# A change to a kernel

A Trainium2 kernel in Tile for eight cores. Each change is traced through the code before it is run; then its result is given, and at the end why.

## The inputs

From the reference program:

~~~python
kernel_name = 'mk_seq_preln_d1_jaxref_r4_1f2186'
~~~

The reference program's inputs, by name, type and shape, before any split over the cores:

~~~text
L0_attn_x: bfloat16 [1, 4096, 512]
L0_attn_A_log: bfloat16 [512, 16]
L0_attn_D: bfloat16 [512]
L0_attn_x_proj_w: bfloat16 [160, 512]
L0_attn_dt_proj_w: bfloat16 [512, 128]
L0_attn_dt_proj_b: bfloat16 [512]
L0_ffn_router_logits: bfloat16 [512, 8]
L0_ffn_gating_einsum: bfloat16 [8, 2, 512, 512]
L0_ffn_linear: bfloat16 [8, 512, 512]
L0_ffn_per_expert_scale: bfloat16 [8]
L0_ffn_router_scale: bfloat16 [512]
~~~

## The kernel

This version passes the check below.

~~~python
import concourse.tile as tile
import concourse.bass as bass
from concourse import mybir
F32 = mybir.dt.float32
BF = mybir.dt.bfloat16
OP = mybir.AluOpType
AF = mybir.ActivationFunctionType
AX = mybir.AxisListType
ET = mybir.EngineType
G = [list(range(8))]
MESH = ("core_a", "core_b", "hbm")
CH = [128, 128, 128, 128]
NC = len(CH)
WARM = 14
BASE = [8 * sum(CH[:c]) for c in range(NC)]
def input_shard_spec():
    return {
        "L0_attn_A_log": (MESH, None),
        "L0_ffn_gating_einsum": (MESH, None, None, None),
    }
def kernel(tc, ins, outs):
    nc = tc.nc
    x = ins["L0_attn_x"]
    out = outs[0]
    pid = nc.sync.partition_id()
    dld = [nc.dram_tensor(f"dld{c}", [64, 8, n], F32) for c, n in enumerate(CH)]
    bcd = [nc.dram_tensor(f"bcd{c}", [32, 8, n], F32) for c, n in enumerate(CH)]
    rud = [nc.dram_tensor(f"rud{c}", [128, 8, n], BF) for c, n in enumerate(CH)]
    yrd = [nc.dram_tensor(f"yrd{c}", [n, 8, 64], F32) for c, n in enumerate(CH[:-1])]
    ogd = [nc.dram_tensor(f"ogd{c}", [n, 8, 512], BF) for c, n in enumerate(CH)]
    with tc.sbuf_pool(name="w", bufs=1) as W, tc.sbuf_pool(name="sc", bufs=2) as A:
        early_cm = tc.sbuf_pool(name="early", bufs=1)
        E = early_cm.__enter__()
        xbs = {}
        wx = E.tile([128, 512], BF, name="wx")
        wbc = E.tile([32, 512], BF, name="wbc")
        wdt = E.tile([128, 4, 128], BF, name="wdt")
        bt = W.tile([8, 2, 64], BF, name="bt")
        gl = E.tile([128, 8, 512], BF, name="gl")
        dbc = W.tile([128, 512], BF, name="dbc")
        alog = E.tile([8, 128], BF, name="alog")
        rw = E.tile([128, 4, 8], BF, name="rw")
        rs = E.tile([4, 128], BF, name="rs")
        pes = W.tile([128, 8], BF, name="pes")
        def ldx(c):
            n = CH[c]
            xbs[c] = A.tile([128, 512], BF, name="xb")
            nc.sync.dma_start(out=xbs[c][0:n], in_=x[0, bass.ds(pid * n + BASE[c], n), :])
        nc.scalar.dma_start(out=wx[:], in_=ins["L0_attn_x_proj_w"][0:128, :])
        nc.scalar.dma_start(out=alog[:], in_=ins["L0_attn_A_log"].rearrange("(j d) n -> j (d n)", j=8))
        nc.scalar.dma_start(out=wdt[:], in_=ins["L0_attn_dt_proj_w"].rearrange("(a p) r -> p a r", p=128))
        ldx(0)
        nc.sync.dma_start(out=wbc[:], in_=ins["L0_attn_x_proj_w"][128:160, :])
        for k in range(2):
            nc.sync.dma_start(out=bt[:, k, :], in_=ins["L0_attn_dt_proj_b"].rearrange("(s d) -> s d", s=8))
        nc.sync.dma_start(out=gl[:], in_=ins["L0_ffn_gating_einsum"][0].rearrange("g (a p) f -> p (g a) f", p=128))
        nc.sync.dma_start(out=dbc[:], in_=ins["L0_attn_D"][:].partition_broadcast(128))
        ldx(1)
        nc.sync.dma_start(out=rw[:], in_=ins["L0_ffn_router_logits"].rearrange("(a p) e -> p a e", p=128))
        nc.sync.dma_start(out=rs[:], in_=ins["L0_ffn_router_scale"].rearrange("(a p) -> a p", p=128))
        nc.sync.dma_start(out=pes[:], in_=ins["L0_ffn_per_expert_scale"][:].partition_broadcast(128))
        nhalf = W.tile([128, 1], F32, name="nhalf")
        idb = W.tile([128, 128], BF, name="idb")
        idf = W.tile([128, 128], F32, name="idf")
        seld = W.tile([128, 8, 128], BF, name="seld")
        idd = W.tile([128, 2, 128], BF, name="idd")
        sel32 = W.tile([128, 4, 32], F32, name="sel32")
        nc.vector.memset(nhalf[:], -0.5)
        kw = dict(allow_small_or_imprecise_dtypes=True)
        it = E.tile([128, 128], F32, name="it")
        it3 = E.tile([128, 8, 8, 16], BF, name="it3")
        it2 = E.tile([128, 2, 2, 64], F32, name="it2")
        it5 = E.tile([128, 4, 32], F32, name="it5")
        t1 = E.tile([128, 1024], BF, name="t1")
        t2 = E.tile([128, 128], F32, name="t2")
        pre = W.tile([128, 1], F32, name="pre")
        def consts1():
            nc.scalar.activation(pre[:], nhalf[:], AF.Softplus)
            nc.gpsimd.iota(it[:], pattern=[[-1, 128]], base=0, channel_multiplier=1, **kw)
            nc.gpsimd.iota(it3[:], pattern=[[-8, 8], [-1, 8], [0, 16]], base=0, channel_multiplier=1, **kw)
            nc.gpsimd.iota(it2[:], pattern=[[-64, 2], [0, 2], [-1, 64]], base=0, channel_multiplier=1, **kw)
            nc.gpsimd.iota(it5[:], pattern=[[128, 4], [-16, 32]], base=0, channel_multiplier=1, **kw)
            nc.vector.tensor_scalar(idf[:], it[:], 0.0, None, OP.is_equal)
            nc.vector.tensor_copy(idb[:], idf[:])
        def consts2():
            i3 = it3[:].rearrange("p a b c -> p (a b c)")
            nc.vector.tensor_scalar(t1[:], i3, 0.0, None, OP.is_equal)
            nc.vector.scalar_tensor_tensor(seld[:].rearrange("p a b -> p (a b)"), i3, 64.0, t1[:], OP.is_equal, OP.add)
            nc.vector.tensor_scalar(idd[:], it2[:].rearrange("p a b c -> p a (b c)"), 0.0, None, OP.is_equal)
            i5 = it5[:].rearrange("p a b -> p (a b)")
            nc.vector.tensor_scalar(t2[:], i5, 0.0, None, OP.is_ge)
            nc.vector.scalar_tensor_tensor(sel32[:].rearrange("p a b -> p (a b)"), i5, 15.0, t2[:], OP.is_le, OP.mult)
        wxT = W.tile([128, 4, 128], BF, name="wxT")
        wbcT = W.tile([128, 4, 32], BF, name="wbcT")
        wdtT = W.tile([128, 8, 2, 64], BF, name="wdtT")
        asc = W.tile([128, 8], F32, name="asc")
        rwf = W.tile([128, 4, 8], F32, name="rwf")
        wg = W.tile([128, 8, 4, 1024], BF, name="wg")
        hlast = W.tile([128, 8], F32, name="hlast")
        rec0 = E.tile([128, 8, 2 * CH[0]], BF, name="rec0")
        yrl = W.tile([128, 8, 64], F32, name="yrl")
        shared = [d[:] for d in dld + bcd + rud + yrd + ogd] + [wg[:].rearrange("p r a h -> p (r a h)"), rec0[:].rearrange("p a b -> p (a b)"), yrl[:].rearrange("p a b -> p (a b)")]
        cc_cm = tc.collective(replica_groups=G, shared_outs=shared, sems=5 * NC + 4)
        cc = cc_cm.__enter__()
        sems = list(cc.sems)
        def exchange(dst, src, **kw):
            sem = sems.pop()
            inc = cc.remote_dma_broadcast_einops(dst, src, remote_sem=sem, **kw)
            cc.wait_inc(sem, inc, acquire=[dst])
        A2A = dict(rearrange="R P S F -> S P R F")
        AG = dict(repeat="R p f -> S p R f")
        with tc.psum_pool(name="qps", bufs=1) as Q:
            def bank(tag, shape, dt=F32):
                return Q.tile(shape, dt, name=tag, bufs=2 if tag == "gp" else 1)
            xds, recus, BCs = {}, {}, {}
            sent = set()
            def prologue(c):
                n = CH[c]
                def ps(shape, dt=F32):
                    return bank("tk", shape, dt)
                st = A.tile([128, 6], F32, name="st")
                mv = A.tile([128, 2], F32, name="mv")
                rstd = A.tile([128, 1], F32, name="rstd")
                xc = xbs[c][0:n]
                nc.vector.bn_stats(st[0:n], xc)
                nc.vector.bn_aggr(mv[0:n], st[0:n])
                nc.vector.tensor_scalar(rstd[0:n], mv[0:n, 1:2], 1e-5, None, OP.add)
                yield
                nc.gpsimd.tensor_tensor(rstd[0:n], rstd[0:n], nhalf[0:n], OP.pow)
                yield
                yield "dve"
                u = A.tile([128, 512], F32, name="u", bufs=1)
                uh = A.tile([128, 512], BF, name="uh", bufs=1)
                ul = A.tile([128, 512], BF, name="ul", bufs=1)
                nc.vector.tensor_scalar(u[0:n], xc, mv[0:n, 0:1], rstd[0:n], OP.subtract, OP.mult)
                yield
                nc.scalar.copy(uh[0:n], u[0:n])
                yield
                uT = A.tile([128, 4, 2, n], BF, name="uT", bufs=1)
                def tr(k, src):
                    tp = ps([128, 4, n], BF)
                    for a in range(4):
                        nc.tensor.transpose(tp[:, a, :], src[0:n, a * 128:(a + 1) * 128], idb[0:n, 0:n])
                    return tp
                yield "tk"
                tp = tr(0, uh)
                yield
                nc.scalar.copy(uT[:, :, 0, :], tp[:])
                rel()
                yield "dve"
                nc.vector.tensor_sub(ul[0:n], u[0:n], uh[0:n])
                yield "tk"
                tp = tr(1, ul)
                yield
                nc.scalar.copy(uT[:, :, 1, :], tp[:])
                rel()
                xd = A.tile([128, 512], F32, name="xd", bufs=3)
                nc.gpsimd.tensor_mul(xd[0:n], u[0:n], dbc[0:n])
                yield
                nc.gpsimd.tensor_add(xd[0:n], xd[0:n], xc)
                xds[c] = xd
                def proj(dst, w):
                    for k in range(2):
                        for a in range(4):
                            nc.tensor.matmul(dst[:], w[:, a, :], uT[:, a, k, :], start=(a + k == 0), stop=(a + k == 4))
                yield "tk"
                ps_r = ps([128, n])
                proj(ps_r, wxT)
                yield
                drh = A.tile([128, n], BF, name="drh", bufs=1)
                drl = A.tile([128, n], BF, name="drl", bufs=1)
                nc.scalar.copy(drh[:], ps_r[:])
                yield "dve"
                nc.vector.tensor_sub(drl[:], ps_r[:], drh[:])
                rel()
                yield "tk"
                ps_b = ps([32, n])
                proj(ps_b, wbcT)
                yield
                paybc = A.tile([32, n], F32, name="paybc", bufs=1)
                nc.scalar.copy(paybc[:], ps_b[:])
                rel()
                yield
                exchange(bcd[c][:], paybc[:], **AG)
                sp = A.tile([128, 8, n], F32, name="sp", bufs=1)
                payu = A.tile([128, 8, n], BF, name="payu", bufs=1)
                for hf in range(2):
                    yield "tk"
                    yield "pre"
                    p = ps([128, 4, n])
                    for i in range(4):
                        s = 4 * hf + i
                        nc.tensor.matmul(p[:, i, :], bt[:].rearrange("p a b -> p (a b)"), idb[0:8, s:s + 1].broadcast_to([8, n]), start=True, stop=False)
                        lw = wdtT[:, s].rearrange("p a b -> p (a b)")
                        nc.tensor.matmul(p[:, i, :], lw, drh[:], start=False, stop=False)
                        nc.tensor.matmul(p[:, i, :], lw, drl[:], start=False, stop=True)
                    yield "exp"
                    nc.scalar.activation(sp[:, 4 * hf:4 * hf + 4, :], p[:], AF.Softplus)
                    rel()
                for hf in range(2):
                    yield "tk"
                    pu = ps([128, 4, n])
                    for i in range(4):
                        s = 4 * hf + i
                        for k in range(2):
                            nc.tensor.matmul(pu[:, i, :], idd[:, s % 2, :], uT[:, s // 2, k, :], start=(k == 0), stop=(k == 1))
                    sl = slice(4 * hf, 4 * hf + 4)
                    yield "dve"
                    nc.vector.tensor_mul(payu[0:64, sl, :], sp[0:64, sl, :], pu[0:64])
                    nc.vector.tensor_mul(sp[64:128, sl, :], sp[64:128, sl, :], pu[64:128])
                    rel()
                    yield
                    nc.scalar.copy(payu[64:128, sl, :], sp[64:128, sl, :])
                    if hf == 0:
                        exchange(dld[c][:], sp[0:64], **A2A)
                for hf in range(2):
                    sl = slice(4 * hf, 4 * hf + 4)
                    yield "dve"
                    nc.vector.tensor_sub(payu[64:128, sl, :], sp[64:128, sl, :], payu[64:128, sl, :])
                yield
                exchange(rud[c][:], payu[:], **A2A)
                sent.add(c)
            def pro01(c, extra):
                n = CH[c]
                t_u0, t_u1, t_r, t_p0, t_p1, t_d0, t_d1, t_b = (
                    ("gp", "gp", "up", "tk", "up", "gp", "gp", "tk") if c == 0 else ("y", "acc", "y", "du", "du", "y", "acc", "y"))
                st = A.tile([128, 6], F32, name="st")
                mv = A.tile([128, 2], F32, name="mv")
                rstd = A.tile([128, 1], F32, name="rstd")
                xc = xbs[c][0:n]
                nc.vector.bn_stats(st[0:n], xc)
                nc.vector.bn_aggr(mv[0:n], st[0:n])
                nc.vector.tensor_scalar(rstd[0:n], mv[0:n, 1:2], 1e-5, None, OP.add)
                yield
                nc.gpsimd.tensor_tensor(rstd[0:n], rstd[0:n], nhalf[0:n], OP.pow)
                yield
                u = A.tile([128, 512], F32, name="u" if c == 0 else "u2", bufs=1)
                uh = A.tile([128, 512], BF, name="uh" if c == 0 else "ob", bufs=1)
                ul = A.tile([128, 512], BF, name="ul" if c == 0 else "u2b", bufs=1 if c == 0 else 2)
                nc.vector.tensor_scalar(u[0:n], xc, mv[0:n, 0:1], rstd[0:n], OP.subtract, OP.mult)
                yield
                nc.scalar.copy(uh[0:n], u[0:n])
                yield
                uT = A.tile([128, 4, 2, n], BF, name="uT" if c == 0 else "yt", bufs=1)
                def tr(tag, src):
                    tp = bank(tag, [128, 4, n], BF)
                    for a in range(4):
                        nc.tensor.transpose(tp[:, a, :], src[0:n, a * 128:(a + 1) * 128], idb[0:n, 0:n])
                    return tp
                tp0 = tr(t_u0, uh)
                nc.vector.tensor_sub(ul[0:n], u[0:n], uh[0:n])
                extra()
                yield
                nc.scalar.copy(uT[:, :, 0, :], tp0[:])
                tp1 = tr(t_u1, ul)
                yield
                nc.vector.tensor_copy(uT[:, :, 1, :], tp1[:])
                yield
                def proj(dst, w):
                    for k in range(2):
                        for a in range(4):
                            nc.tensor.matmul(dst[:], w[:, a, :], uT[:, a, k, :], start=(a + k == 0), stop=(a + k == 4))
                ps_r = bank(t_r, [128, n])
                proj(ps_r, wxT)
                yield
                drh = A.tile([128, n], BF, name="drh", bufs=1) if c == 0 else A.tile([128, n], BF, name="ge")
                drl = A.tile([128, n], BF, name="drl", bufs=1) if c == 0 else A.tile([128, n], BF, name="ub")
                nc.scalar.copy(drh[:], ps_r[:])
                def pum(pu, hf):
                    for i in range(4):
                        s = 4 * hf + i
                        for k in range(2):
                            nc.tensor.matmul(pu[:, i, :], idd[:, s % 2, :], uT[:, s // 2, k, :], start=(k == 0), stop=(k == 1))
                def dt(tag, hf):
                    p = bank(tag, [128, 4, n])
                    for i in range(4):
                        s = 4 * hf + i
                        nc.tensor.matmul(p[:, i, :], bt[:].rearrange("p a b -> p (a b)"), idb[0:8, s:s + 1].broadcast_to([8, n]), start=True, stop=False)
                        lw = wdtT[:, s].rearrange("p a b -> p (a b)")
                        nc.tensor.matmul(p[:, i, :], lw, drh[:], start=False, stop=False)
                        nc.tensor.matmul(p[:, i, :], lw, drl[:], start=False, stop=True)
                    return p
                sl = [slice(0, 4), slice(4, 8)]
                if c == 0:
                    pu = [bank(t_p0, [128, 4, n])[:], None]
                else:
                    pu2 = Q.tile([128, 8, n], F32, name="du")
                    pu = [pu2[:, 0:4, :], pu2[:, 4:8, :]]
                pum(pu[0], 0)
                yield
                nc.vector.tensor_sub(drl[:], ps_r[:], drh[:])
                yield
                d0 = dt(t_d0, 0)
                yield
                sp = A.tile([128, 8, n], F32, name="sp", bufs=1) if c == 0 else A.tile([128, 8, n], F32, name="Y", bufs=3)
                du = A.tile([128, 8, n], F32, name="Y", bufs=3)
                pay = A.tile([128, 8, 2, n], BF, name="X", bufs=5)
                d1 = dt(t_d1, 1)
                nc.scalar.activation(sp[:, sl[0], :], d0[:], AF.Softplus)
                yield
                if c == 0:
                    pu[1] = bank(t_p1, [128, 4, n])[:]
                pum(pu[1], 1)
                nc.vector.tensor_mul(du[:, sl[0], :], sp[:, sl[0], :], pu[0])
                if c == 0:
                    nc.scalar.copy(pay[:, sl[0], 0, :], sp[:, sl[0], :])
                nc.scalar.activation(sp[:, sl[1], :], d1[:], AF.Softplus)
                yield
                nc.scalar.copy(pay[:, sl[0], 1, :], du[:, sl[0], :])
                nc.vector.tensor_mul(du[:, sl[1], :], sp[:, sl[1], :], pu[1])
                if c == 0:
                    nc.gpsimd.tensor_sub(pay[64:128, sl[0], 0, :], sp[64:128, sl[0], :], pay[64:128, sl[0], 0, :])
                    nc.scalar.copy(pay[:, sl[1], 0, :], sp[:, sl[1], :])
                ps_b = bank(t_b, [32, n])
                proj(ps_b, wbcT)
                yield
                nc.scalar.copy(pay[:, sl[1], 1, :], du[:, sl[1], :])
                nc.vector.tensor_sub(pay[64:128, sl[0], 1, :], du[64:128, sl[0], :], pay[64:128, sl[0], 1, :])
                paybc = A.tile([32, n], F32, name="paybc", bufs=1) if c == 0 else A.tile([32, n], F32, name="ac")
                nc.vector.tensor_copy(paybc[:], ps_b[:])
                if c == 0:
                    nc.gpsimd.tensor_sub(pay[64:128, sl[1], 0, :], sp[64:128, sl[1], :], pay[64:128, sl[1], 0, :])
                yield
                nc.vector.tensor_sub(pay[64:128, sl[1], 1, :], du[64:128, sl[1], :], pay[64:128, sl[1], 1, :])
                exchange(bcd[c][:], paybc[:], **AG)
                yield
                if c == 0:
                    exchange(rec0[:], pay[:].rearrange("p s k t -> p s (k t)"), **A2A)
                else:
                    exchange(dld[c][:], sp[0:64], **A2A)
                    exchange(rud[c][:], pay[:, :, 1, :], **A2A)
                sent.add(c)
                yield
                xd = A.tile([128, 512], F32, name="xd", bufs=3)
                nc.gpsimd.tensor_mul(xd[0:n], u[0:n], dbc[0:n])
                nc.gpsimd.tensor_add(xd[0:n], xd[0:n], xc)
                xds[c] = xd
            def ldbc(c):
                T = 8 * CH[c]
                r = []
                if c:
                    recus[c] = A.tile([128, 8, CH[c]], BF, name="recu")
                    nc.sync.dma_start(out=recus[c][:], in_=rud[c][:])
                for k in range(2):
                    t = A.tile([128, T], F32, name="Bq" if k == 0 else "Cq")
                    nc.sync.dma_start(out=t[:], in_=bcd[c][16 * k:16 * k + 16].rearrange("p r t -> p (r t)").unsqueeze(0).broadcast_to([8, 16, T]))
                    r.append(t)
                BCs[c] = r
            sm = {}
            def wprep1():
                tq = Q.tile([128, 2048], BF, name="du")
                sm[0] = tq
                for a in range(4):
                    nc.tensor.transpose(tq[:, a * 128:(a + 1) * 128], wx[:, a * 128:(a + 1) * 128], idb[:])
                for a in range(4):
                    nc.tensor.transpose(tq[:, 512 + a * 128:512 + (a + 1) * 128], wdt[:, a, :], idb[:])
                for a in range(4):
                    nc.tensor.transpose(tq[:, 1024 + a * 32:1024 + (a + 1) * 32], wbc[:, a * 128:(a + 1) * 128], idb[0:32, 0:32])
                nc.tensor.transpose(tq[:, 1152:1160], alog[:], idb[0:8, 0:8])
            rsT = E.tile([128, 4], F32, name="rsT")
            alT = E.tile([128, 8], F32, name="alT")
            def wprep2():
                tq = sm[0]
                nc.scalar.copy(wxT[:].rearrange("p a b -> p (a b)"), tq[:, 0:512])
                for k in range(2):
                    nc.vector.tensor_copy(wdtT[:, :, k, :], tq[:, 512:1024].rearrange("p (s d) -> p s d", s=8))
                nc.vector.tensor_copy(wbcT[:].rearrange("p a b -> p (a b)"), tq[:, 1024:1152])
                nc.vector.tensor_copy(alT[:], tq[:, 1152:1160])
            def wprep3():
                tr_ = bank("tk", [128, 4], BF)
                nc.tensor.transpose(tr_[:], rs[:], idb[0:4, 0:4])
                nc.vector.tensor_scalar(rsT[:], tr_[:], float(512.0 ** -0.5), None, OP.mult)
                nc.scalar.activation(asc[:], alT[:], AF.Exp)
                nc.vector.tensor_scalar(asc[:], asc[:], -1.0, None, OP.mult)
                for a in range(4):
                    nc.vector.tensor_scalar(rwf[:, a, :], rw[:, a, :], rsT[:, a:a + 1], None, OP.mult)
            wgT = E.tile([128, 4, 1024], BF, name="wgT")
            def wgate(a):
                tpu = bank("gp", [128, 1024], BF)
                for m in range(8):
                    nc.tensor.transpose(tpu[:, m * 128:(m + 1) * 128], gl[:, m, a * 128:(a + 1) * 128], idb[:])
                nc.vector.tensor_copy(wgT[:, a, 0:512], tpu[:, 0:512])
                nc.scalar.copy(wgT[:, a, 512:1024], tpu[:, 512:1024])
            def wsend(a):
                exchange(wg[:, :, a, :], wgT[:, a, :], **AG)
            steps = [(c, j) for c in range(NC) for j in range(8)]
            X, Y, DU, DL, yps = {}, {}, {}, {}, {}
            def ld(s):
                if s >= len(steps):
                    return
                c, j = steps[s]
                T = 8 * CH[c]
                X[s] = A.tile([128, T], F32, name="X", bufs=5)
                if c == 0:
                    return
                nc.sync.dma_start(out=X[s][:], in_=dld[c][8 * j:8 * j + 8].rearrange("p r t -> p (r t)").unsqueeze(1).broadcast_to([8, 16, T]))
            def duB(s):
                if s >= len(steps):
                    return
                c, j = steps[s]
                n = CH[c]
                DU[s] = Q.tile([128, 8 * n], F32, name="du")
                if c == 0:
                    DL[s] = []
                    for g in range(2):
                        p = bank("gp", [128, 4 * n])
                        nc.tensor.matmul(p[:], seld[:, j, :], rec0[:, 4 * g:4 * g + 4, 0:n], start=True, stop=True)
                        DL[s].append(p)
                    for g in range(2):
                        nc.tensor.matmul(DU[s][:, g * 4 * n:(g + 1) * 4 * n], seld[:, j, :], rec0[:, 4 * g:4 * g + 4, n:2 * n], start=True, stop=True)
                    for g in range(2):
                        nc.scalar.activation(X[s][:, g * 4 * n:(g + 1) * 4 * n], DL[s][g][:], AF.Exp, scale=asc[:, j:j + 1])
                    return
                for g in range(2):
                    nc.tensor.matmul(DU[s][:, g * 4 * n:(g + 1) * 4 * n], seld[:, j, :], recus[c][:, 4 * g:4 * g + 4, :], start=True, stop=True)
            def ex(s):
                if s >= len(steps):
                    return
                c, j = steps[s]
                if c == 0:
                    return
                nc.scalar.activation(X[s][:], X[s][:], AF.Exp, scale=asc[:, j:j + 1])
            def db(s):
                if s >= len(steps):
                    return
                c, j = steps[s]
                Y[s] = A.tile([128, 8 * CH[c]], F32, name="Y", bufs=3)
                nc.vector.tensor_mul(Y[s][:], DU[s][:], BCs[c][0][:])
            def sc(s):
                c, j = steps[s]
                T = 8 * CH[c]
                nc.vector.tensor_tensor_scan(Y[s][:], X[s][:], Y[s][:], 0.0 if c == 0 else hlast[:, j:j + 1], OP.mult, OP.add)
            def hl(s):
                if s < 0:
                    return
                c, j = steps[s]
                T = 8 * CH[c]
                if c < NC - 1:
                    nc.scalar.copy(hlast[:, j:j + 1], Y[s][:, T - 1:T])
            def pm(s):
                c, j = steps[s]
                nc.gpsimd.tensor_mul(X[s][:], Y[s][:], BCs[c][1][:])
            def ns(s):
                if s < 0:
                    return
                c, j = steps[s]
                n = CH[c]
                if j == 0:
                    yps[c] = Q.tile([128, 2, 2 * n], F32, name="y")
                for g in range(4):
                    nc.tensor.matmul(yps[c][32 * g:32 * g + 32, j // 4, :], sel32[:, j % 4, :], X[s][:, g * 2 * n:(g + 1) * 2 * n],
                                     start=(j % 4 == 0), stop=(j % 4 == 3), tile_position=(0, 32 * g), skip_group_check=True)
            M = {}
            def post(c):
                n = CH[c]
                ysb = A.tile([128, 2, 2 * n], F32, name="u2T", bufs=1)
                nc.scalar.copy(ysb[:], yps[c][:])
                yield "tk"
                yT = bank("tk", [128, 2, 2, 128])
                for jh in range(2):
                    for tb in range(2):
                        nc.tensor.transpose(yT[0:n, jh, tb, :], ysb[:, jh, tb * n:(tb + 1) * n], idf[:])
                yield
                yt = A.tile([128, 8, 64], F32, name="yt", bufs=1)
                for jh in range(2):
                    nc.scalar.copy(yt[0:n, :, jh * 32:(jh + 1) * 32].rearrange("p (g t) c -> p t g c", t=2),
                                   yT[0:n, jh].rearrange("p t (g c) -> p t g c", g=4))
                rel()
                yield
                if c < NC - 1:
                    yr = A.tile([128, 8, 64], F32, name="yr", bufs=1)
                    exchange(yrd[c][:], yt[0:n], **A2A)
                    for _ in range(5):
                        yield
                    nc.sync.dma_start(out=yr[0:n], in_=yrd[c][:])
                    for _ in range(3):
                        yield
                else:
                    yr = yrl
                    exchange(yr[0:n], yt[0:n], **A2A)
                    for _ in range(4):
                        yield
                x1 = A.tile([128, 512], F32, name="x1")
                st = A.tile([128, 6], F32, name="st")
                mv = A.tile([128, 2], F32, name="mv")
                rstd = A.tile([128, 1], F32, name="rstd")
                r2 = A.tile([128, 1], F32, name="r2")
                yield "dve"
                nc.vector.tensor_add(x1[0:n], yr[0:n].rearrange("p a b -> p (a b)"), xds[c][0:n])
                nc.vector.bn_stats(st[0:n], x1[0:n])
                nc.vector.bn_aggr(mv[0:n], st[0:n])
                nc.vector.tensor_scalar(rstd[0:n], mv[0:n, 1:2], 1e-5, None, OP.add)
                yield
                nc.gpsimd.tensor_tensor(rstd[0:n], rstd[0:n], nhalf[0:n], OP.pow)
                yield
                yield "dve"
                u2 = A.tile([128, 512], F32, name="u2", bufs=1)
                nc.vector.tensor_scalar(u2[0:n], x1[0:n], mv[0:n, 0:1], rstd[0:n], OP.subtract, OP.mult)
                nc.vector.tensor_mul(r2[0:n], mv[0:n, 1:2], rstd[0:n])
                nc.vector.tensor_mul(r2[0:n], r2[0:n], rstd[0:n])
                nc.vector.tensor_scalar(r2[0:n], r2[0:n], 1e-6, None, OP.add)
                yield "tk"
                nc.gpsimd.tensor_tensor(r2[0:n], r2[0:n], nhalf[0:n], OP.pow)
                tps = bank("tk", [128, 4, n])
                for a in range(4):
                    nc.tensor.transpose(tps[:, a, :], u2[0:n, a * 128:(a + 1) * 128], idf[0:n, 0:n])
                yield
                u2T = A.tile([128, 4, n], F32, name="u2T", bufs=1)
                u2b = A.tile([128, 4, n], BF, name="u2b")
                nc.scalar.copy(u2T[:], tps[:])
                nc.scalar.copy(u2b[:], tps[:])
                rel()
                yield "tk"
                lps = bank("tk", [128, 8])
                for a in range(4):
                    nc.tensor.matmul(lps[0:n], u2T[:, a, :], rwf[:, a, :], start=(a == 0), stop=(a == 3))
                yield "dve"
                lg = A.tile([128, 16], F32, name="lg")
                mx = A.tile([128, 8], F32, name="mx")
                nm = A.tile([128, 1], F32, name="nm")
                rep = A.tile([128, 16], F32, name="rep")
                exx = A.tile([128, 8], F32, name="exx")
                wt = A.tile([128, 8], F32, name="wt")
                sm = A.tile([128, 1], F32, name="sm")
                nc.vector.memset(lg[0:n, 8:16], -3e38)
                nc.vector.tensor_scalar(lg[0:n, 0:8], lps[0:n], r2[0:n], None, OP.mult)
                rel()
                nc.vector.max(mx[0:n], lg[0:n, 0:8])
                nc.vector.tensor_scalar(nm[0:n], mx[0:n, 0:1], -1.0, None, OP.mult)
                nc.vector.memset(mx[0:n, 2:8], -3e38)
                nc.vector.match_replace(rep[0:n], mx[0:n], lg[0:n], 3e38)
                nc.vector.tensor_tensor(wt[0:n], rep[0:n, 0:8], lg[0:n, 0:8], OP.not_equal)
                yield "exp"
                nc.scalar.activation(exx[0:n], lg[0:n, 0:8], AF.Exp, bias=nm[0:n])
                yield
                yield "dve"
                nc.vector.tensor_mul(wt[0:n], wt[0:n], exx[0:n])
                nc.vector.reduce_sum(sm[0:n], wt[0:n], axis=AX.X)
                nc.vector.reciprocal(sm[0:n], sm[0:n])
                nc.vector.scalar_tensor_tensor(wt[0:n], wt[0:n], sm[0:n], pes[0:n], OP.mult, OP.mult)
                yield "tk"
                wtp = bank("tk", [8, n])
                nc.tensor.transpose(wtp[:], wt[0:n], idf[0:n, 0:n])
                yield
                wT = A.tile([8, n], BF, name="wT", bufs=1)
                nc.scalar.copy(wT[:], wtp[:])
                rel()
                wb = A.tile([128, 8, n], BF, name="wb")
                for hf in range(2):
                    yield "tk"
                    wbp = bank("tk", [128, 4, n])
                    for i in range(4):
                        e = 4 * hf + i
                        nc.tensor.matmul(wbp[:, i, :], idb[0:8, e:e + 1].broadcast_to([8, 128]), wT[:], start=True, stop=True)
                    yield
                    nc.scalar.copy(wb[:, 4 * hf:4 * hf + 4, :], wbp[:])
                    rel()
                    if hf == 0:
                        M[c] = dict(x1=x1, u2b=u2b, wb=wb)
                    experts.extend((c, e) for e in range(4 * hf, 4 * hf + 4))
            experts, GU, ACT_ = [], {}, {}
            def uw(k):
                c, e = k
                m = M[c]
                n = CH[c]
                t = A.tile([128, 4, n], BF, name="u2w", bufs=2)
                nc.gpsimd.tensor_mul(t[:], m["u2b"][:], m["wb"][:, e:e + 1, :].broadcast_to([128, 4, n]))
                m[e] = t
            def gu(k):
                c, e = k
                m = M[c]
                n = CH[c]
                gp = bank("gp", [128, 4, n])
                up = bank("up", [128, 4, n])
                for kk, (dst, src) in enumerate(((gp, m["u2b"]), (up, m[e]))):
                    if kk:
                        point()
                    for h in range(4):
                        for a in range(4):
                            o = kk * 512 + h * 128
                            nc.tensor.matmul(dst[:, h, :], wg[:, e, a, o:o + 128], src[:, a, :], start=(a == 0), stop=(a == 3))
                ub = A.tile([128, 4, n], BF, name="ub")
                nc.scalar.copy(ub[:], up[:])
                GU[k] = (gp, ub)
            def act(k):
                c, e = k
                n = CH[c]
                gp, ub = GU.pop(k)
                ge = A.tile([128, 4, n], BF, name="ge")
                nc.scalar.activation(ge[:], gp[:], AF.Gelu_apprx_tanh)
                ACT_[k] = (ge, ub)
            def mul(k):
                c, e = k
                n = CH[c]
                ge, ub = ACT_.pop(k)
                ac = A.tile([128, 4, n], BF, name="ac")
                nc.vector.tensor_mul(ac[:], ub[:], ge[:])
                ACT_[k] = ac
            def dn(k):
                c, e = k
                n = CH[c]
                ac = ACT_.pop(k)
                if e == 0:
                    M[c]["acc"] = Q.tile([128, 512], F32, name="acc")
                acc = M[c]["acc"]
                for h in range(4):
                    nc.tensor.matmul(acc[0:n], ac[:, h, :], lin[:, e, h, :], start=(e == 0 and h == 0), stop=(e == 7 and h == 3), skip_group_check=True)
                if e == 7:
                    tasks.append(fin(c))
            def fin(c):
                    n = CH[c]
                    acc = M[c]["acc"]
                    ob = A.tile([128, 512], BF, name="ob", bufs=1)
                    nc.vector.tensor_add(ob[0:n], acc[0:n], M[c]["x1"][0:n])
                    yield
                    exchange(ogd[c][:], ob[0:n], **AG)
                    for _ in range(6):
                        yield
                    nc.sync.dma_start(out=out[0, BASE[c]:BASE[c] + 8 * n, :].rearrange("(r p) f -> p r f", p=n), in_=ogd[c][:])
            lock, tasks, want, man_on = [None], [], {}, [False]
            def rel():
                lock[0] = None
            def point(*kinds):
                for t in list(tasks):
                    w = want.get(t)
                    if w == "tk":
                        if lock[0] is not None:
                            continue
                        lock[0] = t
                    elif w is not None and w not in kinds and scanning[0]:
                        continue
                    w = next(t, "end")
                    if w == "end":
                        tasks.remove(t)
                        want.pop(t, None)
                    else:
                        want[t] = w
            def later():
                for c in range(2, NC):
                    yield from prologue(c)
            man = tc.manual_schedule(engines={ET.PE, ET.Activation, ET.DVE, ET.Pool, ET.SP})
            man.__enter__()
            wu = A.tile([128, 512], BF, name="ac")
            nc.vector.memset(wu[:], 0.0)
            consts1()
            wps = bank("up", [128, 512])
            for _ in range(WARM):
                nc.tensor.matmul(wps[:], wu[:, 0:128], wu[:], start=True, stop=True)
            p0 = pro01(0, wprep2)
            p1 = pro01(1, lambda: None)
            next(p0)
            next(p0)
            next(p0)
            wprep1()
            consts2()
            LAG = 4
            for k in range(40):
                a = next(p0, "end")
                if k == 14:
                    ldbc(0)
                    for s in range(3):
                        ld(s)
                b = next(p1, "end") if k >= LAG else None
                if a == "end" and b == "end":
                    break
            wprep3()
            for c in range(2, NC):
                ldx(c)
            scanning = [True]
            ex(0)
            duB(0)
            db(0)
            for a in range(2):
                wgate(a)
                wsend(a)
            NS = len(steps)
            pend, cur = [], []
            for s in range(NS):
                even = s % 2 == 0
                c, j = steps[s]
                if s == 0:
                    tasks.append(later())
                if even:
                    pend, cur = cur, experts[:2]
                    del experts[:2]
                    for k in cur:
                        uw(k)
                    ex(s + 1)
                    if pend:
                        dn(pend[0])
                    point("pre")
                else:
                    if len(cur) > 1:
                        gu(cur[1])
                    point()
                    if cur:
                        act(cur[0])
                duB(s + 1)
                ns(s - 1)
                if j == 0 and c > 0:
                        tasks.insert(0, post(c - 1))
                point()
                sc(s)
                if even and len(pend) > 1:
                    mul(pend[1])
                hl(s - 1)
                pm(s)
                if even:
                    ex(s + 2)
                    point("dve", "exp")
                else:
                    point("dve")
                db(s + 1)
                if even:
                    if cur:
                        gu(cur[0])
                    point()
                else:
                    if len(pend) > 1:
                        dn(pend[1])
                    point()
                    if len(cur) > 1:
                        act(cur[1])
                    if cur:
                        mul(cur[0])
                point("dve")
                if s in (1, 3):
                    wsend(2 + s // 2)
                if s in (0, 2):
                    wgate(2 + s // 2)
                if s == 7:
                    early_cm.__exit__(None, None, None)
                    lin_cm = tc.sbuf_pool(name="lin", bufs=1, reuse_waits="tile")
                    L = lin_cm.__enter__()
                    lin = L.tile([128, 8, 4, 512], BF, name="lin")
                if 7 <= s <= 14:
                    e = s - 7
                    nc.sync.dma_start(out=lin[:, e], in_=ins["L0_ffn_linear"][e].rearrange("(a p) f -> p a f", p=128))
                if j == 4 and c + 1 < NC:
                    assert c + 1 in sent, c
                    ldbc(c + 1)
                ld(s + 3)
            scanning[0] = False
            hl(NS - 1)
            ns(NS - 1)
            tasks.append(post(NC - 1))
            if len(cur) > 1:
                mul(cur[1])
            prev = cur
            while experts or prev or tasks:
                if experts:
                    k = experts.pop(0)
                    if k[1] not in M[k[0]]:
                        uw(k)
                    gu(k)
                    if experts:
                        uw(experts[0])
                    point()
                    act(k)
                    mul(k)
                    prev.append(k)
                    if len(prev) > 1:
                        dn(prev.pop(0))
                elif prev:
                    dn(prev.pop(0))
                point()
            man.__exit__(None, None, None)
            cc_cm.__exit__(None, None, None)
            lin_cm.__exit__(None, None, None)
~~~

## The check

Each version is built for the chip and then run in the instruction-level simulator with its race detector on. The run must end, and the outputs must be finite and agree with the reference within bounds. A version can fail by a data race, a semaphore race, a deadlock, NaN or inf, wrong values, a read of memory that it has not written, or a refusal by the build. The simulator fills memory that was never written with NaN and refuses most reads of bytes that still belong to an earlier tile. Tile gives a tile its slot at its first write; tiles of one tag take their slots in the order in which the code first writes them, while other ready work may be reordered; a deadlock over slots is found when the kernel is built.

## Change 1, to the kernel above

~~~diff
--- before.py
+++ after.py
@@ -35,7 +35,7 @@
         wx = E.tile([128, 512], BF, name="wx")
         wbc = E.tile([32, 512], BF, name="wbc")
         wdt = E.tile([128, 4, 128], BF, name="wdt")
-        bt = W.tile([8, 2, 64], BF, name="bt")
+        bt = W.tile([128, 2, 64], BF, name="bt")
         gl = E.tile([128, 8, 512], BF, name="gl")
         dbc = W.tile([128, 512], BF, name="dbc")
         alog = E.tile([8, 128], BF, name="alog")
@@ -51,8 +51,9 @@
         nc.scalar.dma_start(out=wdt[:], in_=ins["L0_attn_dt_proj_w"].rearrange("(a p) r -> p a r", p=128))
         ldx(0)
         nc.sync.dma_start(out=wbc[:], in_=ins["L0_attn_x_proj_w"][128:160, :])
+        nc.vector.memset(bt[:], 0.0)
         for k in range(2):
-            nc.sync.dma_start(out=bt[:, k, :], in_=ins["L0_attn_dt_proj_b"].rearrange("(s d) -> s d", s=8))
+            nc.sync.dma_start(out=bt[0:8, k, :], in_=ins["L0_attn_dt_proj_b"].rearrange("(s d) -> s d", s=8))
         nc.sync.dma_start(out=gl[:], in_=ins["L0_ffn_gating_einsum"][0].rearrange("g (a p) f -> p (g a) f", p=128))
         nc.sync.dma_start(out=dbc[:], in_=ins["L0_attn_D"][:].partition_broadcast(128))
         ldx(1)
@@ -113,7 +114,7 @@
             def bank(tag, shape, dt=F32):
                 return Q.tile(shape, dt, name=tag, bufs=2 if tag == "gp" else 1)
             xds, recus, BCs = {}, {}, {}
-            sent = set()
+            sent, added = set(), set()
             def prologue(c):
                 n = CH[c]
                 def ps(shape, dt=F32):
@@ -154,11 +155,6 @@
                 yield
                 nc.scalar.copy(uT[:, :, 1, :], tp[:])
                 rel()
-                xd = A.tile([128, 512], F32, name="xd", bufs=3)
-                nc.gpsimd.tensor_mul(xd[0:n], u[0:n], dbc[0:n])
-                yield
-                nc.gpsimd.tensor_add(xd[0:n], xd[0:n], xc)
-                xds[c] = xd
                 def proj(dst, w):
                     for k in range(2):
                         for a in range(4):
@@ -190,7 +186,7 @@
                     p = ps([128, 4, n])
                     for i in range(4):
                         s = 4 * hf + i
-                        nc.tensor.matmul(p[:, i, :], bt[:].rearrange("p a b -> p (a b)"), idb[0:8, s:s + 1].broadcast_to([8, n]), start=True, stop=False)
+                        nc.tensor.matmul(p[:, i, :], bt[:].rearrange("p a b -> p (a b)"), idb[:, s:s + 1].broadcast_to([128, n]), start=True, stop=False)
                         lw = wdtT[:, s].rearrange("p a b -> p (a b)")
                         nc.tensor.matmul(p[:, i, :], lw, drh[:], start=False, stop=False)
                         nc.tensor.matmul(p[:, i, :], lw, drl[:], start=False, stop=True)
@@ -220,10 +216,17 @@
                 yield
                 exchange(rud[c][:], payu[:], **A2A)
                 sent.add(c)
+                while c - 3 not in added:
+                    yield
+                xd = A.tile([128, 512], F32, name="xd", bufs=3)
+                nc.gpsimd.tensor_mul(xd[0:n], u[0:n], dbc[0:n])
+                yield
+                nc.gpsimd.tensor_add(xd[0:n], xd[0:n], xc)
+                xds[c] = xd
             def pro01(c, extra):
                 n = CH[c]
                 t_u0, t_u1, t_r, t_p0, t_p1, t_d0, t_d1, t_b = (
-                    ("gp", "gp", "up", "tk", "up", "gp", "gp", "tk") if c == 0 else ("y", "acc", "y", "du", "du", "y", "acc", "y"))
+                    ("y", "acc", "y", "du", "du", "y", "acc", "y") if c == 1 else ("gp", "gp", "up", "tk", "up", "gp", "gp", "tk"))
                 st = A.tile([128, 6], F32, name="st")
                 mv = A.tile([128, 2], F32, name="mv")
                 rstd = A.tile([128, 1], F32, name="rstd")
@@ -234,14 +237,14 @@
                 yield
                 nc.gpsimd.tensor_tensor(rstd[0:n], rstd[0:n], nhalf[0:n], OP.pow)
                 yield
-                u = A.tile([128, 512], F32, name="u" if c == 0 else "u2", bufs=1)
-                uh = A.tile([128, 512], BF, name="uh" if c == 0 else "ob", bufs=1)
-                ul = A.tile([128, 512], BF, name="ul" if c == 0 else "u2b", bufs=1 if c == 0 else 2)
+                u = A.tile([128, 512], F32, name="u2" if c == 1 else "u", bufs=1)
+                uh = A.tile([128, 512], BF, name="ob" if c == 1 else "uh", bufs=1)
+                ul = A.tile([128, 512], BF, name="u2b" if c == 1 else "ul", bufs=2 if c == 1 else 1)
                 nc.vector.tensor_scalar(u[0:n], xc, mv[0:n, 0:1], rstd[0:n], OP.subtract, OP.mult)
                 yield
                 nc.scalar.copy(uh[0:n], u[0:n])
                 yield
-                uT = A.tile([128, 4, 2, n], BF, name="uT" if c == 0 else "yt", bufs=1)
+                uT = A.tile([128, 4, 2, n], BF, name="yt" if c == 1 else "uT", bufs=1)
                 def tr(tag, src):
                     tp = bank(tag, [128, 4, n], BF)
                     for a in range(4):
@@ -249,22 +252,26 @@
                     return tp
                 tp0 = tr(t_u0, uh)
                 nc.vector.tensor_sub(ul[0:n], u[0:n], uh[0:n])
-                extra()
                 yield
                 nc.scalar.copy(uT[:, :, 0, :], tp0[:])
                 tp1 = tr(t_u1, ul)
                 yield
                 nc.vector.tensor_copy(uT[:, :, 1, :], tp1[:])
+                extra()
                 yield
                 def proj(dst, w):
                     for k in range(2):
                         for a in range(4):
                             nc.tensor.matmul(dst[:], w[:, a, :], uT[:, a, k, :], start=(a + k == 0), stop=(a + k == 4))
+                xd = A.tile([128, 512], F32, name="xd", bufs=3)
+                nc.gpsimd.tensor_mul(xd[0:n], u[0:n], dbc[0:n])
+                nc.gpsimd.tensor_add(xd[0:n], xd[0:n], xc)
+                xds[c] = xd
                 ps_r = bank(t_r, [128, n])
                 proj(ps_r, wxT)
                 yield
-                drh = A.tile([128, n], BF, name="drh", bufs=1) if c == 0 else A.tile([128, n], BF, name="ge")
-                drl = A.tile([128, n], BF, name="drl", bufs=1) if c == 0 else A.tile([128, n], BF, name="ub")
+                drh = A.tile([128, n], BF, name="drh", bufs=1) if c != 1 else A.tile([128, n], BF, name="ge")
+                drl = A.tile([128, n], BF, name="drl", bufs=1) if c != 1 else A.tile([128, n], BF, name="ub")
                 nc.scalar.copy(drh[:], ps_r[:])
                 def pum(pu, hf):
                     for i in range(4):
@@ -275,13 +282,13 @@
                     p = bank(tag, [128, 4, n])
                     for i in range(4):
                         s = 4 * hf + i
-                        nc.tensor.matmul(p[:, i, :], bt[:].rearrange("p a b -> p (a b)"), idb[0:8, s:s + 1].broadcast_to([8, n]), start=True, stop=False)
+                        nc.tensor.matmul(p[:, i, :], bt[:].rearrange("p a b -> p (a b)"), idb[:, s:s + 1].broadcast_to([128, n]), start=True, stop=False)
                         lw = wdtT[:, s].rearrange("p a b -> p (a b)")
                         nc.tensor.matmul(p[:, i, :], lw, drh[:], start=False, stop=False)
                         nc.tensor.matmul(p[:, i, :], lw, drl[:], start=False, stop=True)
                     return p
                 sl = [slice(0, 4), slice(4, 8)]
-                if c == 0:
+                if c != 1:
                     pu = [bank(t_p0, [128, 4, n])[:], None]
                 else:
                     pu2 = Q.tile([128, 8, n], F32, name="du")
@@ -292,13 +299,13 @@
                 yield
                 d0 = dt(t_d0, 0)
                 yield
-                sp = A.tile([128, 8, n], F32, name="sp", bufs=1) if c == 0 else A.tile([128, 8, n], F32, name="Y", bufs=3)
+                sp = A.tile([128, 8, n], F32, name="sp", bufs=1) if c != 1 else A.tile([128, 8, n], F32, name="Y", bufs=3)
                 du = A.tile([128, 8, n], F32, name="Y", bufs=3)
                 pay = A.tile([128, 8, 2, n], BF, name="X", bufs=5)
                 d1 = dt(t_d1, 1)
                 nc.scalar.activation(sp[:, sl[0], :], d0[:], AF.Softplus)
                 yield
-                if c == 0:
+                if c != 1:
                     pu[1] = bank(t_p1, [128, 4, n])[:]
                 pum(pu[1], 1)
                 nc.vector.tensor_mul(du[:, sl[0], :], sp[:, sl[0], :], pu[0])
@@ -316,7 +323,7 @@
                 yield
                 nc.scalar.copy(pay[:, sl[1], 1, :], du[:, sl[1], :])
                 nc.vector.tensor_sub(pay[64:128, sl[0], 1, :], du[64:128, sl[0], :], pay[64:128, sl[0], 1, :])
-                paybc = A.tile([32, n], F32, name="paybc", bufs=1) if c == 0 else A.tile([32, n], F32, name="ac")
+                paybc = A.tile([32, n], F32, name="paybc", bufs=1) if c != 1 else A.tile([32, n], F32, name="ac")
                 nc.vector.tensor_copy(paybc[:], ps_b[:])
                 if c == 0:
                     nc.gpsimd.tensor_sub(pay[64:128, sl[1], 0, :], sp[64:128, sl[1], :], pay[64:128, sl[1], 0, :])
@@ -331,10 +338,6 @@
                     exchange(rud[c][:], pay[:, :, 1, :], **A2A)
                 sent.add(c)
                 yield
-                xd = A.tile([128, 512], F32, name="xd", bufs=3)
-                nc.gpsimd.tensor_mul(xd[0:n], u[0:n], dbc[0:n])
-                nc.gpsimd.tensor_add(xd[0:n], xd[0:n], xc)
-                xds[c] = xd
             def ldbc(c):
                 T = 8 * CH[c]
                 r = []
@@ -487,6 +490,7 @@
                 r2 = A.tile([128, 1], F32, name="r2")
                 yield "dve"
                 nc.vector.tensor_add(x1[0:n], yr[0:n].rearrange("p a b -> p (a b)"), xds[c][0:n])
+                added.add(c)
                 nc.vector.bn_stats(st[0:n], x1[0:n])
                 nc.vector.bn_aggr(mv[0:n], st[0:n])
                 nc.vector.tensor_scalar(rstd[0:n], mv[0:n, 1:2], 1e-5, None, OP.add)
@@ -636,7 +640,7 @@
                     else:
                         want[t] = w
             def later():
-                for c in range(2, NC):
+                for c in range(3, NC):
                     yield from prologue(c)
             man = tc.manual_schedule(engines={ET.PE, ET.Activation, ET.DVE, ET.Pool, ET.SP})
             man.__enter__()
@@ -644,27 +648,32 @@
             nc.vector.memset(wu[:], 0.0)
             consts1()
             wps = bank("up", [128, 512])
-            for _ in range(WARM):
-                nc.tensor.matmul(wps[:], wu[:, 0:128], wu[:], start=True, stop=True)
-            p0 = pro01(0, wprep2)
-            p1 = pro01(1, lambda: None)
-            next(p0)
-            next(p0)
-            next(p0)
+            def warm(k):
+                for _ in range(k):
+                    nc.tensor.matmul(wps[:], wu[:, 0:128], wu[:], start=True, stop=True)
+            def nothing():
+                pass
+            warm(14)
+            ps3 = [pro01(0, wprep2), pro01(1, nothing), pro01(2, nothing)]
+            next(ps3[0])
+            next(ps3[0])
+            next(ps3[0])
             wprep1()
-            consts2()
-            LAG = 4
-            for k in range(40):
-                a = next(p0, "end")
+            LAG = (0, 4, 10)
+            for k in range(60):
+                r = [next(p, "end") if k >= l else None for p, l in zip(ps3, LAG)]
+                if k == 3:
+                    ldx(2)
+                if k == 4:
+                    consts2()
                 if k == 14:
                     ldbc(0)
                     for s in range(3):
                         ld(s)
-                b = next(p1, "end") if k >= LAG else None
-                if a == "end" and b == "end":
+                if r == ["end"] * 3:
                     break
             wprep3()
-            for c in range(2, NC):
+            for c in range(3, NC):
                 ldx(c)
             scanning = [True]
             ex(0)
~~~

### Trace

1. Hunks in order.
 - `bt` grows from 8 to 128 partitions, with a memset first and DMAs into `bt[0:8]`.
 - `added` is a new set.
 - `prologue` writes `xd` at its end, behind `while c - 3 not in added`.
 - The bias matmul (twice) contracts over 128 rows.
 - `pro01` flips its tests so that chunk 2 takes chunk 0's tags (`u`, `uh`, `ul`, `uT`, `drh`, `drl`, `sp`, `paybc`, banks gp/up/tk).
 - `extra()` moves two yields later, and `xd` moves before `ps_r`.
 - `post` records `added.add(c)`.
 - `later` starts at 3.
 - The driver runs three generators with lags 0, 4 and 10, with `ldx(2)` at k=3 and `consts2()` at k=4.

2. `bt`. Are rows 8..127 defined before the matmul reads them? `nc.vector.memset(bt[:], 0.0)` writes all 128 rows, then two DMAs fill rows 0..7 for k=0 and 1. Tile orders the overlapping writes and the reads. `idb[:, s:s+1]` is one-hot at row s with all 128 rows written by `consts1`, so the product is row s of `bt` plus exact zeros. Both operands have 128 rows from partition 0. A [128, 2, 64] bf16 tile costs 256 bytes a partition, as the [8, 2, 64] one reserved. Closed.

3. Yields of `pro01`: Y1 rstd, Y2 pow, Y3 u, Y4 uh, Y5 first transpose and ul, Y6 second transpose, Y7 uT and `extra`, Y8 xd and ps_r, Y9 drh and pum 0, Y10 drl, Y11 d0, Y12 d1 and first softplus, Y13 pum 1, Y14 ps_b, Y15 paybc, Y16 bcd exchange, Y17 the other exchanges. Chunk 0 stands at Y3 before the loop, so k=0 gives Y4, k=4 gives Y8, k=13 gives Y17. Chunk 1 is at Y1 at k=4 and Y17 at k=20. Chunk 2 is at Y1 at k=10, Y17 at k=26, and ends at k=27, where all three return "end" and the loop breaks, below 60.

4. Are the weights and constants written before use? `wprep2` runs in the trip k=3, and the first `proj` with `wxT` is in k=4. `wdtT` is first read at Y11 (k=7), `wbcT` at Y14 (k=10). `consts2` follows trip k=4; `idd` is first read by `pum` at Y9, k=5. `seld` and `sel32` are read after the loop. The `du` bank of `tq` is held until k=3, and chunk 1 takes `du` at k=12. Closed.

5. `xb` has two slots and is read last by the `xd` add. `ldx(2)` is written at k=3, while chunk 0's `xd` add is traced only at k=4. Can this DMA overwrite x early, or lock up? Tile's release of a tile depends on all its accessors, gathered before slots are given, so the SP queue holds the DMA until the Pool add. That add needs `u` (DVE, already issued) and `dbc` (an SP DMA queued earlier). Nothing before it on Pool or DVE waits for an SP instruction behind `ldx(2)`, since `rw`, `rs`, `pes` and `gl` come earlier. There is no cycle. `ldx(3)` waits for chunk 1's `xd` add, traced at k=11.

6. Chunk 2 on chunk 0's single-slot tags. `u`: last read k=4, rewritten k=12. `uT`: last read by ps_b at k=10, rewritten k=15. `drh`, `drl`: last read at k=8, rewritten from k=18. `sp`: last read by the Pool subtract at k=11, rewritten k=21. `paybc`: the exchange at k=12 reads it, and the slot waits for that before k=24. Every release is traced well before the next write.

7. PSUM for chunk 2. `up` carries ps_r (last read at Y10) then pu[1] at Y13; `tk` carries pu[0] (read at Y13) then ps_b at Y14; gp's two slots carry tp0, tp1, d0, d1. Chunk 0 ran the same succession and its last tile of each was read by k=11. Chunk 1 uses only y, acc and du. The banks stay gp 2, up 1, tk 1, du 2, y 1, acc 1, eight in all, as the Trainium skill's PSUM page allows.

8. `Y`, three slots. First writes: du(0) k=9, sp(1) k=15, du(1) k=16, du(2) k=22. The fourth takes du(0)'s slot, last read k=12. `Y[0]` then takes whichever slot is free first, du(1)'s (last read k=19) or sp(1)'s (its exchange is issued at k=20). `X`, five slots: pay 0 at k=9, pay 1 at k=17, pay 2 at k=23, then X[0], X[1]; X[2] waits only for the rec0 exchange. Although `ld` calls `tile()` at k=14, the chunk 0 X tiles are first written in `duB`, after the loop.

9. Does chunk 2 send the right payload? The remaining `if c == 0` guards leave chunk 2 in the `else`: `sp[0:64]` to `dld[2]` and `pay[:, :, 1, :]` to `rud[2]`. Plane 1 is filled for both halves, and rows 64..127 receive the residual. Plane 0 is not sent. `wait_inc` belongs to each exchange; the count is bcd 4, rec0 1, dld 3, rud 3, wg 4, yr 4, og 4 = 23 of 24 semaphores.

10. `xd`, three slots with four chunks. Chunks 0 to 2 fill them in the loop. Chunk 3 yields until `added` holds 0, which `post(0)` (inserted at s=8) sets after its DVE add, so the Pool write waits on an add traced earlier. Could the loop hold the lock? Its `yield` carries None and `rel()` has run, so others advance. `sent.add(3)` precedes it, so the assertion at s=20 does not depend on it. `u(3)` and `xb(3)` have no later claimant. `xds[3]` is read only by `post(3)` after the scan.

11. Nothing found fails. The riskiest new access is the `ldx(2)` load into chunk 0's slot before its last reader is traced; the release that depends on every accessor closes it, and the Pool add hangs on nothing behind it. The forecast is a pass, with some doubt over slots.

Verdict before the run: it passes the check (chance of passing: 80 in 100).

### Result

The version passed the check.

## Why change 1 passed

A near version deadlocked:

~~~text
concourse.bass_interp.DeadlockException: Deadlock detected!
Tile xd_699 (needed by I-700, InstTensorTensor from kernel.py::159) is waiting for a slot of tag 'xd' (without tag= or offset=, a tile's tag is its name) of pool 'sc' (bufs=3); all of that tag's slots are held by xd_236, xd_358, xd_466.
If the tiles on a line above must be live at the same time, raise bufs= for their tag or give some of them another tag.
Core 0, ins I-703, InstTensorTensor from kernel.py::443 deadlocked waiting for instruction I-700, InstTensorTensor from kernel.py::159 to start in instruction I-703
[cut]
~~~

From that version to this one:

~~~diff
--- before.py
+++ after.py
@@ -115,5 +115,5 @@
                 return Q.tile(shape, dt, name=tag, bufs=2 if tag == "gp" else 1)
             xds, recus, BCs = {}, {}, {}
-            sent = set()
+            sent, added = set(), set()
             def prologue(c):
                 n = CH[c]
@@ -156,9 +156,4 @@
                 nc.scalar.copy(uT[:, :, 1, :], tp[:])
                 rel()
-                xd = A.tile([128, 512], F32, name="xd", bufs=3)
-                nc.gpsimd.tensor_mul(xd[0:n], u[0:n], dbc[0:n])
-                yield
-                nc.gpsimd.tensor_add(xd[0:n], xd[0:n], xc)
-                xds[c] = xd
                 def proj(dst, w):
                     for k in range(2):
@@ -222,4 +217,11 @@
                 exchange(rud[c][:], payu[:], **A2A)
                 sent.add(c)
+                while c - 3 not in added:
+                    yield
+                xd = A.tile([128, 512], F32, name="xd", bufs=3)
+                nc.gpsimd.tensor_mul(xd[0:n], u[0:n], dbc[0:n])
+                yield
+                nc.gpsimd.tensor_add(xd[0:n], xd[0:n], xc)
+                xds[c] = xd
             def pro01(c, extra):
                 n = CH[c]
@@ -489,4 +491,5 @@
                 yield "dve"
                 nc.vector.tensor_add(x1[0:n], yr[0:n].rearrange("p a b -> p (a b)"), xds[c][0:n])
+                added.add(c)
                 nc.vector.bn_stats(st[0:n], x1[0:n])
                 nc.vector.bn_aggr(mv[0:n], st[0:n])
@@ -662,5 +665,5 @@
                 if k == 3:
                     ldx(2)
-                if k == 6:
+                if k == 4:
                     consts2()
                 if k == 14:
~~~

The easiest place to break was `xd`: `bufs=3`, but four chunks write it. `pro01` now fills slots for chunks 0, 1 and 2 before the scan, and a slot is freed only by the add of `xds[c]` in `post(c)`.

In the near version, `prologue(3)` wrote `xd` right after the second `uT` copy. `later()` starts at s=0 and `post(0)` is inserted only at s=8, so that Pool multiply came before the add that frees chunk 0's slot. The message names `xd_699` waiting, with all slots held by `xd_236`, `xd_358`, `xd_466`. The Pool instruction stuck behind it, I-703, is `pm`'s multiply: the diff puts the `x1` add of `post` at line 490 of the near version, and `pm`'s `tensor_mul` stands 47 lines above it, at 443. `ns` needs `pm`'s product, and through `yps` and the `yrd` exchange `post(0)` needs `ns`: a cycle.

The passing version moves the write behind `while c - 3 not in added`, and `added.add(c)` stands right after the freeing add. The Pool multiply is thus issued only after that add. The old kernel wrote chunk 2's `xd` in the scan too, which put the fourth write later.

The near version also ran `consts2()` after trip k=6, though `pum` reads `idd` in trip k=5. That fault is not run; k=4 removes it.

The trace in hindsight. The forecast was right. Step 10 decided it: it has the three slots, the fourth writer, and "the Pool write waits on an add traced earlier". It does not spell out that a blocked Pool multiply also stops `pm`. Step 4 closes the order of `consts2()` at k=4 before `pum` at k=5.

False: step 11, "The riskiest new access is the `ldx(2)` load"; the near run broke at chunk 3's `xd`, while it already held `ldx(2)` at k=3.

The recounts hold: trips 13, 20 and 26 for Y17, end at k=27, eight PSUM banks, 23 of 24 semaphores. The pass settles the doubt over slots for this build; it says nothing about the chip.

To carry over. When a change makes earlier work fill every slot of a tag, check that the next write of that tag, on an engine whose order `manual_schedule` fixes, is not issued on that engine ahead of the instruction that frees a slot or of work that instruction needs.
